# A change to a kernel

A Trainium2 kernel in raw Bass. Each change is traced through the code before it is run; then its result is given, and at the end why.

## The inputs

From the reference program:

~~~python
kernel_name = 'mk_recurrent_d1_jaxref_r2_9564ea'
_drawn_inputs = setup_inputs
def setup_inputs(seed: int=0):
    np.random.seed(seed)
    _w = jnp.asarray
    def _L0_attn_setup():
        import jax, jax.numpy as jnp
        import numpy as np
        D_MODEL = 1024
        N_HEADS = 16
        HEAD_DIM = D_MODEL // N_HEADS
        SCALE = HEAD_DIM ** (-0.5)
        key = jax.random.key(seed)
        ks = jax.random.split(key, 9)
        B, L, D = (4, 2048, D_MODEL)
        s = 1.0 / np.sqrt(D)
        inp = {'x': jax.random.normal(ks[0], (B, L, D), dtype=jnp.float32)}
        inp['Wq'] = jax.random.normal(ks[1], (D, D), dtype=jnp.float32) * s
        inp['bq'] = jnp.zeros((D,), dtype=jnp.float32)
        inp['Wk'] = jax.random.normal(ks[2], (D, D), dtype=jnp.float32) * s
        inp['bk'] = jnp.zeros((D,), dtype=jnp.float32)
        inp['Wv'] = jax.random.normal(ks[3], (D, D), dtype=jnp.float32) * s
        inp['bv'] = jnp.zeros((D,), dtype=jnp.float32)
        inp['Wo'] = jax.random.normal(ks[4], (D, D), dtype=jnp.float32) * s
        inp['bo'] = jnp.zeros((D,), dtype=jnp.float32)
        return inp
    _L0_attn_in = _L0_attn_setup()
    def _L0_ffn_setup():
        import jax, jax.numpy as jnp
        import numpy as np
        E = 8
        K = 2
        CAP = 256
        H = 1024
        F = 4096
        key = jax.random.key(seed)
        ks = jax.random.split(key, 6)
        inp = {'hidden_states': jax.random.normal(ks[0], (2, 512, H), jnp.float32), 'router_w': jax.random.normal(ks[1], (E, H), jnp.float32) * (0.01 / np.sqrt(H)), 'w1': jax.random.normal(ks[2], (F, H), jnp.float32) * (1.0 / np.sqrt(H)), 'b1': jax.random.normal(ks[3], (F,), jnp.float32) * 0.01, 'w2': jax.random.normal(ks[4], (H, F), jnp.float32) * (1.0 / np.sqrt(F)), 'b2': jax.random.normal(ks[5], (H,), jnp.float32) * 0.01}
        return inp
    _L0_ffn_in = _L0_ffn_setup()
    _d = {'L0_attn_x': _L0_attn_in['x'], 'L0_attn_Wq': _L0_attn_in['Wq'], 'L0_attn_bq': _L0_attn_in['bq'], 'L0_attn_Wk': _L0_attn_in['Wk'], 'L0_attn_bk': _L0_attn_in['bk'], 'L0_attn_Wv': _L0_attn_in['Wv'], 'L0_attn_bv': _L0_attn_in['bv'], 'L0_attn_Wo': _L0_attn_in['Wo'], 'L0_attn_bo': _L0_attn_in['bo'], 'L0_ffn_router_w': _L0_ffn_in['router_w'], 'L0_ffn_w1': _L0_ffn_in['w1'], 'L0_ffn_b1': _L0_ffn_in['b1'], 'L0_ffn_w2': _L0_ffn_in['w2'], 'L0_ffn_b2': _L0_ffn_in['b2']}
    _x0 = _d['L0_attn_x']
    _d['L0_attn_x'] = jax.random.normal(jax.random.fold_in(jax.random.key(seed), 1), (4, 1024, 1024), dtype=_x0.dtype)
    del _x0
    return _d
def setup_inputs(seed=0):
    import zlib
    import numpy as np
    out = dict(_drawn_inputs(seed))
    spreads = {'L0_attn_bq': (0.0, 0.432),
     'L0_attn_bk': (0.0, 0.333),
     'L0_attn_bv': (0.0, 0.1),
     'L0_attn_bo': (0.0, 2.0)}
    factors = {'L0_ffn_b1': 8.0, 'L0_ffn_b2': 8.0}
    for name, (base, spread) in spreads.items():
        noise = np.random.default_rng([zlib.crc32(name.encode()), seed]).standard_normal(out[name].shape)
        drawn = base * np.exp(spread * noise) if base else spread * noise
        out[name] = jnp.asarray(drawn.astype(out[name].dtype))
    for name, factor in factors.items():
        out[name] = (out[name] * factor).astype(out[name].dtype)
    return out
~~~

## The kernel

This version passes the check below. Parts that the changes do not touch are left out, as marked.

~~~python
from contextlib import ExitStack
import numpy as np
import concourse.bass as bass
from concourse import mybir
F32 = mybir.dt.float32
F16 = mybir.dt.float16
I32 = mybir.dt.int32
U32 = mybir.dt.uint32
ALU = mybir.AluOpType
ACT = mybir.ActivationFunctionType
AX = mybir.AxisListType
ds = bass.ds
P = 128
TOKENS, D, F = 4096, 1024, 4096
SEQ = 1024
EXPERTS, TOPK, CAPACITY = 8, 2, 256
# ... lines 17 to 19 left out
TILES = TOKENS // P
TOKEN_BLOCKS = TOKENS // 512
SEQ_TILES = SEQ // P
CH = D // P
SLOTS = EXPERTS * CAPACITY
SLOT_TILES = SLOTS // P
BLOCK = 512
BLOCKS = SLOTS // BLOCK
WIDE = SLOTS + P
# ... lines 29 to 40 left out
HI, LO = 0, 1
# ... lines 42 to 46 left out
A_NAMES = ("11", "12", "S2", "S1", "S4", "S3", "22")
# ... lines 48 to 50 left out
DOWN_INTO = (C11, C11, C21, C22, C12, C22, C21)
DOWN_STARTS = (True, True, False, False, False, True, False)
class Chain:
    def __init__(self, eng, sem, base=0):
        self.eng, self.sem, self.base, self.n = eng, sem, base, 0
# ... lines 56 to 58 left out
    def wait(self):
        self.eng.wait_ge(self.sem, self.base + self.n)
# ... lines 61 to 63 left out
def apart(eng):
    eng.nop(nofuse=True)
def build(nc, x, x_t, w_kv, router, w_up, w_down, b_k, b_v, b_q, b_o, b_1, b_2, out):
# ... lines 67 to 69 left out
    xop_dram = nc.dram_tensor("xop_dram", (7, P, 2, 4, BLOCK), F16, kind="Internal").ap()
    xraw_dram = nc.dram_tensor("xraw_dram", (2, P, 2, 4, 2 * BLOCK), F16, kind="Internal").ap()
    up_dram = nc.dram_tensor("up_dram", (2 * GROUPS, 7, P, 2, BLOCK), F16, kind="Internal").ap()
    up_sums = nc.dram_tensor("up_sums", (2 * GROUPS, P, 4, BLOCK), F32, kind="Internal").ap()
    down_sums = nc.dram_tensor("down_sums", (GROUPS, P, 4, 2 * BLOCK), F32, kind="Internal").ap()
# ... lines 75 to 77 left out
    with ExitStack() as ctx:
        def sb(name, shape, dt):
            return ctx.enter_context(nc.sbuf_tensor(name, shape, dt))
        def sem(name):
            return ctx.enter_context(nc.semaphore(name))
        arena = sb("arena", [P, 33 * 1024], F32)
        xnT = sb("xnT", [P, 2, CH, WIDE], F16)
# ... lines 85 to 89 left out
        x_hl = [part(2 + u, 1).bitcast(F16).rearrange("p (h d) -> p h d", h=2) for u in range(2)]
        xT = [part(4 + u, 1).bitcast(F16).rearrange("p (h c t) -> p h c t", h=2, c=CH) for u in range(2)]
        k_raw, k_exp, v_raw = part(6, 1), part(7, 1), part(8, 1)
        kv_hl = part(9, 1).bitcast(F16).rearrange("p (h e) -> p h e", h=2)
# ... lines 94 to 99 left out
        spare = sb("spare", [P, BLOCK], F32)
# ... lines 101 to 120 left out
        X_NAMES = list(X_AT)
# ... lines 122 to 128 left out
        UP_AT = {"11": 0, "12": 1, "22": 2, "S1": 0, "S4": 1, "S2": 2, "S3": 3}
# ... lines 130 to 136 left out
        def stored(eng, units):
            for u in range(3):
                last = [i for i in range(units) if i % 3 == u][-1:]
# ... lines 140 to 168 left out
        iota_i = xnT_f[:, 1024 * CH + 4 * N4 + 1100:1024 * CH + 4 * N4 + 1100 + P].bitcast(I32)
        ones_f = xnT_f[:, 1024 * CH + 4 * N4 + 1300:1024 * CH + 4 * N4 + 1300 + P]
# ... lines 171 to 173 left out
        xt_in = [xnT_f[:, 4 * 1024 * u:4 * 1024 * (u + 1)].rearrange("p (c t) -> p c t", c=CH) for u in range(2)]
        kv_stage = [xnT_f[:, 13824 + 1024 * c:13824 + 1024 * (c + 1)] for c in range(3)] + [part(n, 1) for n in (10, 11, 14, 15)]
        kv_first = part(16, 1).bitcast(F16).rearrange("p (h e) -> p h e", h=2)
        x_hl_third = part(14, 1).bitcast(F16).rearrange("p (h d) -> p h d", h=2)
        ident = sb("ident", [P, P], F16)
        nident = sb("nident", [P, P], F16)
# ... lines 180 to 186 stand in the diff
        rw_sum = sb("rw_sum", [P, EXPERTS], F32)
        routing = sb("routing", [P, 2 * TILES * EXPERTS + 2 * TOPK * TILES], F32)
# ... lines 189 to 193 left out
        bq_c = sb("bq_c", [P, CH], F32)
        b1_c = sb("b1_c", [P, F // P], F32)
        zero_c = sb("zero_c", [P, 1], F16)
        nothing = part(16, 1)[:, 0:BLOCK // 2]
        rw_in = table(0, "p (c e) -> p c e", c=CH, e=EXPERTS)
# ... lines 199 to 208 left out
        rank_kept = sb("rank_kept", [P, TILES + 2], F32)
# ... lines 210 to 217 left out
        bank = [ctx.enter_context(nc.psum_tensor(f"pair{i}", [P, 2 * BLOCK], F32)) for i in range(4)]
# ... lines 219 to 221 left out
        const_ready = sem("const_ready")
# ... lines 223 to 237 left out
        front_done, front_read = sem("front_done"), sem("front_read")
        sum_loaded, sum_stored = [sem(f"sum_loaded{u}") for u in range(3)], [sem(f"sum_stored{u}") for u in range(3)]
        sum_made, root_step = sem("sum_made"), sem("root_step")
# ... lines 241 to 247 stand in the diff
        win_ready, win_stored = sem("win_ready"), sem("win_stored")
        tail_stored = sem("tail_stored")
        x_filled = sem("x_filled")
# ... lines 251 to 334 left out
        def scores(u):
            return bank[2][:, u * BLOCK:(u + 1) * BLOCK]
        def by_token(u):
            n = (BLOCK // P) * (EXPERTS + 1)
            return bank[3][:, u * BLOCK:u * BLOCK + n].rearrange("p (t e) -> p t e", e=EXPERTS + 1)
        TRANSPOSED, KEPT = ((bank[0], bank[1]), (bank[0], bank[0]), (bank[0], bank[0])), (bank[2], bank[3])
        def turned(t, h):
            return 2 * t + h + 1
        def kept_in(t, h):
            return 6 + 2 * t + h + 1
        def split_ready(eng, q):
# ... lines 346 to 356 stand in the diff
                if b >= 2:
                    sp.wait_ge(scores_done if half else xt_half, b - 1)
                c = slice(CH // 2 * half, CH // 2 * (half + 1))
# ... lines 360 to 365 left out
            def load_x(t):
                if t >= 2:
                    sp.wait_ge(kxlo_ready, t - 1)
# ... lines 369 to 402 left out
            pairs = sp.value_load(loops_i[0:1, 0:1], min_val=3, max_val=TILES // 2)
# ... lines 404 to 407 left out
            with sp.Fori(0, tails) as n:
                at_n = nc.s_assert_within(kept + n * P, 0, SLOTS)
                apart(sp)
                sp.dma_start(win_dram[:, :, ds(at_n, P)], no_sums.unsqueeze(1).to_broadcast((P, CH, P)))\
                  .then_inc(tail_stored, 16)
            sp.wait_ge(tail_stored, 16 * tails + 16)
            apart(sp)
            def load_next(t, u):
                sp.wait_ge(kxlo_ready, t + 1)
                apart(sp)
                sp.dma_start(x_in[u], x_tiles[(t + 2) % TILES]).then_inc(kx_loaded[u], 16)
            def store_sums(t, u):
                at = sp.value_load(start_i[0:1, ds(t, 1)], min_val=0, max_val=SLOTS)
                sp.wait_ge(win_ready, t + 2)
# ... lines 422 to 435 stand in the diff
                if a >= US:
                    b = a - US
# ... lines 438 to 440 left out
                src = (up_sums if name[0] == "S" else w_up)[k, :, UP_AT[name], :]
                sp.dma_start(up_at(a), src).then_inc(up_loaded[a % US], 16)
            def load_down_op(d):
# ... lines 444 to 449 left out
                src = (down_sums[n] if name[0] == "T" else w_down[n].rearrange("p (b c) n -> p b (c n)", b=4))
                sp.dma_start(down_stage[d % DS], src[:, DOWN_AT[name], :]).then_inc(down_loaded[d % DS], 16)
# ... lines 452 to 464 left out
            def load_row(src):
                sp.dma_start(b_row, src.to_broadcast((P, D))).then_inc(row_loaded, 16)
# ... lines 467 to 475 left out
                for i in tiles:
                    sp.dma_start(fs(i, half), s_dram[HALF_TILES * half + i]).then_inc(fs_loaded[i], 16)
# ... lines 478 to 492 stand in the diff
            save_up(0, range(7))
            def save_x_sum(i, name):
# ... lines 495 to 535 left out
            for j in range(7):
# ... lines 537 to 543 left out
                for h in (HI, LO):
                    src = (xop_dram[X_NAMES.index(name), :, h] if name[0] == "T"
                           else xraw_dram[c // 4][:, h, :, s:s + BLOCK])
                    sp.dma_start(x_op(name)[:, h], src).then_inc(x_loaded[j], 16)
# ... lines 548 to 581 left out
        def _(pool):
# ... lines 583 to 595 left out
            nc.gpsimd.iota(iota_i, [[1, P]], base=0, channel_multiplier=0)
            nc.gpsimd.iota(meta[:, :, 0], [[P, TILES]], base=0, channel_multiplier=1)
            nc.gpsimd.memset(meta_s[:, :, 0], NO_ROW)
            nc.gpsimd.memset(meta_s[:, :, 1], 0)
            ch.link(nc.gpsimd.memset(ident[:, :], 0.0))
# ... lines 601 to 603 left out
            nc.gpsimd.affine_select(out=before[:, :], in_=ones[:, :], pattern=[[1, P]], compare_op=ALU.is_gt,
                                    fill=0.0, base=0, channel_multiplier=-1)
            ch.link(nc.gpsimd.affine_select(out=ident[:, :], in_=ident[:, :], pattern=[[-1, P]],
# ... lines 607 to 616 stand in the diff
            def load_unit(u):
                kind, n, c = UNITS[u]
                src = w_up[n] if kind == "up" else w_down[n].rearrange("p (b c) n -> p b (c n)", b=4)
                pool.dma_start(unit_at(u), src[:, :, c * (BLOCK // 2):(c + 1) * (BLOCK // 2)]).then_inc(sum_loaded[u % 3], 16)
            def store_unit(u):
                kind, n, c = UNITS[u]
                to = up_sums[n] if kind == "up" else down_sums[n]
                pool.wait_ge(sum_made, 4 * u + 4)
                pool.dma_start(to[:, :, c * (BLOCK // 2):(c + 1) * (BLOCK // 2)], unit_at(u)).then_inc(sum_stored[u % 3], 16)
# ... lines 626 to 653 left out
            pool.wait_ge(front_done, kept_in(2, LO))
            load_unit(1)
            for u in range(in_time):
# ... lines 657 to 663 stand in the diff
            def save_s(n, sums):
                half = n // GROUPS
                for c, added in sums:
                    pool.wait_ge(down_added, 14 * n + added)
                    tile = HALF_TILES * half + PAIRS * (c // 2)
                    e = slice((c % 2) * BLOCK, (c % 2 + 1) * BLOCK)
# ... lines 670 to 676 left out
            for i, n in enumerate((0, 1, 2, 3, 4, 5, 6, 8)):
                if n > FFN_GROUPS - 1:
                    save_s(FFN_GROUPS - 1, FIRST_SUMS + LAST_SUMS)
                for p in range(8):
                    pool.wait_ge(down_done, 28 * n + 4 * min(p, 6) + 4)
                    if p < 4:
                        t = 4 * i + p
                        pool.indirect_dma_start(
                            meta_dram, bass.IndirectOffsetOnAxis(ap=slot_i[:, t:t + 1].bitcast(U32), axis=0),
                            meta[:, t, :], None, bounds_check=SLOTS - 1, oob_is_err=False).then_inc(meta_stored, 16)
# ... lines 687 to 724 left out
        def _(act):
            act.dma_start(rw_in, router).then_inc(router_loaded, 16)
            def copy(dst, src):
                return nc.scalar.activation(dst, src, ACT.Copy)
            def high_wkv(*qs):
                for q in qs:
                    act.wait_ge(wkv_loaded[q % WL], 16 * (q // WL + 1))
                    nc.scalar.activation(wkv[:, q, HI, :], kv_stage[q % WL], ACT.Copy, scale=WS).then_inc(wkv_hi, 1)
            def high_x(u, n, to):
                act.wait_ge(kx_ready, n)
                nc.scalar.activation(to[:, HI, :], x_in[u], ACT.Copy, scale=XS).then_inc(kxhi_ready, 1)
            def copy_scores(b):
                act.wait_ge(scores_done, b + 1)
                if b >= 2:
                    act.wait_ge(logits_done, b - 1)
                copy(by_expert[b % 2], scores(b % 2)).then_inc(scores_read, 1)
# ... lines 741 to 750 stand in the diff
                e = slice(half * BLOCK, (half + 1) * BLOCK)
                nc.scalar.activation(k_exp[:, e], k_raw[:, e], ACT.Exp)
                nc.scalar.activation(k_raw[:, e], k_raw[:, e], ACT.Relu).then_inc(kexp_ready, 1)
            def high_kv(t, half, to):
# ... lines 755 to 764 stand in the diff
            copy_scores(0)
            copy_turned(0, HI)
            copy_turned(0, LO)
# ... lines 768 to 772 left out
            high_x(1, 2, x_hl[1])
            high_wkv(10, 11)
            copy_turned(1, HI)
            copy_scores(2)
            copy_turned(1, LO)
# ... lines 778 to 802 left out
            at = act.value_load(start_i[0:1, 3:4], min_val=0, max_val=SLOTS)
            copy_kept(2, HI, ds(at, P))
            copy_kept(2, LO, ds(at, P))
            high_x(1, 4, x_hl[1])
            act.wait_ge(tables_ready, 3)
            kept = act.value_load(start_i[0:1, TILES + 1:TILES + 2], min_val=0, max_val=SLOTS)
            tails = act.value_load(loops_i[0:1, 1:2], min_val=1, max_val=SLOT_TILES + 1)
            with act.Fori(0, tails) as n:
                at = nc.s_assert_within(kept + n * P, 0, SLOTS)
                for h in (HI, LO):
                    copy(xnT[:, h, :, ds(at, P)], zero_c[:, :].unsqueeze(2).to_broadcast((P, CH, P)))
            copy(act_scratch[:, :], zero_c[:, :]).then_inc(x_filled, 1)
# ... lines 815 to 832 stand in the diff
            tile(3, 1)
            pairs = act.value_load(loops_i[0:1, 0:1], min_val=3, max_val=TILES // 2)
            with act.Fori(2, pairs) as g:
# ... lines 836 to 838 left out
            def high_x_sum(i):
                half, s, c, b = 1 - i // 16, i % 16 // 8, i % 8 // 2, i % 2
                act.wait_ge(xsum_done, X_ORDER.index(i) + 1)
                nc.scalar.activation(x_sum(half, s, b)[:, HI, c, :], out_bank(2 * c + b), ACT.Copy).then_inc(xsum_hi, 1)
            def high_up(k, j):
# ... lines 844 to 849 left out
                nc.scalar.activation(up_ring(j)[:, HI, :], up_at(a), ACT.Copy, scale=WM).then_inc(up_hi, 1)
# ... lines 851 to 860 left out
            def keep_product(k, i, dst, j):
                act.wait_ge(up_done, 7 * k + j + 1)
                src = chain_bank(k)
                nc.scalar.activation(dst, in_rows(src), ACT.Copy).then_inc(copy_ready, 1)
# ... lines 865 to 889 left out
            def value(k, i):
# ... lines 891 to 893 left out
                if name == "21":
# ... lines 895 to 897 left out
                    src = chain_bank(k)
                else:
                    act.wait_ge(quad_sum, 4 * k + {"11": 1, "22": 3, "12": 4}[name])
                    src = g_block(name)
                col = f_chunk(k, name)
                if is_attention(k // 2):
                    a = 4 * attention_quad(k) + i
                    to = ("S2", "S1")[i % 2]
                    if i < 2:
                        if k:
                            act.wait_ge(g_lo, made_count(k - 1, to))
# ... lines 909 to 1024 left out
            def down(n):
                half = n // GROUPS
                last = n % GROUPS == GROUPS - 1
# ... lines 1028 to 1056 left out
        @block.vector
        def _(dve):
# ... lines 1059 to 1065 stand in the diff
            nc.vector.tensor_reduce(rw_chunks[:, :, :], rw_in.rearrange("p c e -> p e c"),
                                    AX.X, ALU.add).then_inc(zeros_ready, 1)
            dve.wait_ge(const_ready, 1)
            nc.vector.tensor_copy(iota[:, :], iota_i)
            nc.vector.tensor_reduce(meet.unsqueeze(2), ident[:, :].rearrange("p (i r) -> p r i", r=GROUP)[:, 0:EXPERTS + 1, :],
                                    AX.X, ALU.add).then_inc(zeros_ready, 1)
            own = Chain(dve, dve_route)
            def stats_x(u, n, loaded):
# ... lines 1074 to 1089 left out
                for i in range(3):
# ... lines 1091 to 1095 left out
                    last = i == 2
                    nc.vector.scalar_tensor_tensor(rstd[u][:, :] if last else y, a, 1.5, y, ALU.add, ALU.mult)\
                      .then_inc(rstd_ready if last else root_step, 1)
# ... lines 1099 to 1103 left out
            def low_x(u, n, to):
                dve.wait_ge(kxhi_ready, n)
                nc.vector.scalar_tensor_tensor(to[:, LO, :], x_in[u], XS, to[:, HI, :],
                                               ALU.mult, ALU.subtract).then_inc(kxlo_ready, 1)
# ... lines 1108 to 1135 left out
            def read_k(t, half):
                dve.wait_ge(proj_done, 4 * t + half + 1)
# ... lines 1138 to 1145 left out
            def read_v(t, half):
                e = half_row(half)
                dve.wait_ge(proj_done, 4 * t + 2 + half + 1)
                nc.vector.scalar_tensor_tensor(v_raw[:, e], out_bank(2 + half), INV_XW, bv_row[:, e],
                                               ALU.mult, ALU.add).then_inc(proj_read, 1)
            def times_k(t, half):
# ... lines 1152 to 1154 left out
                nc.vector.tensor_tensor(v_raw[:, e], v_raw[:, e], k_exp[:, e], ALU.mult).then_inc(kv_ready, 1)
            def low_kv(t, half, to):
                e = half_row(half)
                dve.wait_ge(kvhi_ready, 2 * t + half + 1)
                nc.vector.scalar_tensor_tensor(to[:, LO, e], v_raw[:, e], KVS, to[:, HI, e],
                                               ALU.mult, ALU.subtract).then_inc(kvlo_ready, 1)
# ... lines 1161 to 1230 left out
            own.link(nc.vector.tensor_copy(rank[:, 0:TILES], out_bank(6)[:, 0:TILES]))
            own.link(nc.vector.scalar_tensor_tensor(rank_kept[:, 0:TILES], rank[:, 0:TILES], 1.0, kept,
# ... lines 1233 to 1239 stand in the diff
            times_k(1, 1)
            last_tile, count = small[:, 5, :], small[:, 6, :]
# ... lines 1242 to 1246 left out
            own.link(nc.vector.scalar_tensor_tensor(last_tile, tile_kept, 0.0, iota[:, 1:TILES + 1],
# ... lines 1248 to 1260 left out
            own.link(nc.vector.tensor_scalar(loops_f[:, 1:2], run_kept[:, TILES - 1:TILES], -1.0, float(SLOTS),
                                             ALU.mult, ALU.add))
            own.link(nc.vector.tensor_scalar(count[:, 0:SLOT_TILES + 1], iota[:, 0:SLOT_TILES + 1], float(P),
# ... lines 1264 to 1267 left out
            own.link(nc.vector.scalar_tensor_tensor(start, start, -float(NO_ROW), kept, ALU.add, ALU.mult))
            own.link(nc.vector.tensor_scalar(start, start, float(NO_ROW), None, ALU.add))
# ... lines 1270 to 1277 stand in the diff
                for c in range(2):
                    ins = nc.vector.scalar_tensor_tensor(
# ... lines 1280 to 1307 stand in the diff
                for half in range(2):
                    low_kv(t, half, kv_hl)
            dve.wait_ge(front_done, kept_in(0, LO))
# ... lines 1311 to 1315 left out
            low_kv(1, 0, kv_hl)
            low_kv(1, 1, kv_hl)
            phi_k(2, 0)
# ... lines 1319 to 1336 stand in the diff
            times_k(2, 0)
            times_k(2, 1)
            low_kv(2, 0, kv_hl)
            low_kv(2, 1, kv_hl)
            tile(3, 1, 1)
            pairs = dve.value_load(loops_i[0:1, 0:1], min_val=3, max_val=TILES // 2)
            with dve.Fori(2, pairs) as g:
                for u in range(2):
                    tile(2 * g + u, u, g)
            def low_x_sum(i):
                half, s, c, b = 1 - i // 16, i % 16 // 8, i % 8 // 2, i % 2
                dve.wait_ge(xsum_hi, X_ORDER.index(i) + 1)
                to = x_sum(half, s, b)
                nc.vector.scalar_tensor_tensor(to[:, LO, c, :], out_bank(2 * c + b), 1.0, to[:, HI, c, :],
                                               ALU.mult, ALU.subtract).then_inc(xsum_lo, 1)
# ... lines 1352 to 1358 stand in the diff
                nc.vector.scalar_tensor_tensor(up_ring(j)[:, LO, :], up_at(a), WM, up_ring(j)[:, HI, :],
                                               ALU.mult, ALU.subtract).then_inc(up_w[j], 16)
            def low_down(n, j):
                d = 7 * n + j
                dve.wait_ge(down_hi, d + 1)
                nc.vector.scalar_tensor_tensor(down_ring[:, j, :, LO, :], down_stage[d % DS].rearrange("p (c n) -> p c n", c=2),
                                               WM, down_ring[:, j, :, HI, :], ALU.mult, ALU.subtract).then_inc(down_w[j], 16)
# ... lines 1366 to 1440 left out
            def low_g(k, name):
                dve.wait_ge(g_hi, made_count(k, name))
                to = g_ops[:, A_NAMES.index(name), k % 2, :, :]
                nc.vector.scalar_tensor_tensor(to[:, LO, :], g_block(name), CS if is_attention(k // 2) else HS,
                                               to[:, HI, :], ALU.mult, ALU.subtract).then_inc(g_lo, 1)
            def add_down(n, j, h):
                dve.wait_ge(down_done, 28 * n + 4 * j + 2 * h + 2)
                half, w, c = n // GROUPS, n % GROUPS, DOWN_INTO[j]
                to = acc[:, 2 * h:2 * h + 2, c, :]
                src = down_banks(j, h)[:, :].rearrange("p (t e) -> p t e", t=2)
# ... lines 1451 to 1466 left out
            def last_add(j, t):
                dve.wait_ge(down_done, 28 * LAST + 14 * (t // 2) + 2 * j + t % 2 + 1)
                dve.wait_ge(down_added, last_at(j, t) - 1)
                to = acc[:, t, DOWN_INTO[j], :]
                nc.vector.scalar_tensor_tensor(to, down_banks(j, t // 2)[:, (t % 2) * BLOCK:(t % 2 + 1) * BLOCK], 1.0 / (CS * WM),
                                               to, ALU.mult, ALU.add).then_inc(down_added, 1)
# ... lines 1473 to 1484 left out
            def quad(k):
# ... lines 1486 to 1488 left out
                last = k % (2 * GROUPS) == 2 * GROUPS - 1
# ... lines 1490 to 1550 left out
            def down(n):
                half = n // GROUPS
                last = n % GROUPS == GROUPS - 1
# ... lines 1554 to 1649 left out
        def _(pe):
            mm = nc.tensor.matmul
# ... lines 1652 to 1657 left out
            def half_scores(b, half):
# ... lines 1659 to 1662 left out
                scores_by_expert(u, range(CH // 2 * half, CH // 2 * (half + 1))).then_inc(scores_done if half else xt_half, 1)
            def scores_by_token(b):
# ... lines 1665 to 1667 left out
                for t in range(BLOCK // P):
                    ins = mm(by_token(u)[:, t, :], by_expert[u][:, t * P:(t + 1) * P], meet, start=True, stop=True)
                ins.then_inc(logits_done, 1)
            def turn(t, h, src):
                for c in range(CH):
# ... lines 1673 to 1681 stand in the diff
                e = slice((n % 2) * BLOCK, (n % 2 + 1) * BLOCK)
                for c in chunks:
                    for i, (a, b) in enumerate(PASSES):
                        ins = mm(out_bank(n), xT[u][:, a, c, :], wkv[:, (n // 2) * CH + c, b, e],
                                 start=(c == first and i == 0), stop=(c == last and i == 2), skip_group_check=True)
                if c == last:
                    ins.then_inc(proj_done, 1)
            def arriving(v, *chunks, first=0):
                for c in chunks:
                    split_ready(pe, CH * v + c)
                    for n in (2 * v, 2 * v + 1):
                        project_chunks(0, n, (c,), first=first)
# ... lines 1694 to 1701 left out
            mm(out_bank(7)[:, 0:EXPERTS], ones_f, rw_chunks[:, :, 0], start=True, stop=True).then_inc(sums_w_done, 1)
            half_scores(0, 1)
            pe.wait_ge(const_ready, 1)
            pe.wait_ge(kxhi_ready, 1)
            turn(0, HI, x_hl[0])
            pe.wait_ge(kxlo_ready, 1)
# ... lines 1708 to 1710 left out
            pe.wait_ge(front_read, turned(0, LO))
# ... lines 1712 to 1723 left out
            pe.wait_ge(front_read, turned(1, HI))
            pe.wait_ge(kxlo_ready, 2)
# ... lines 1726 to 1730 left out
            pe.wait_ge(front_read, turned(1, LO))
# ... lines 1732 to 1765 left out
            mm(out_bank(4), before[:, :], picks, start=True, stop=True)
            mm(out_bank(5), ones[:, :], picks, start=True, stop=True).then_inc(places_ready, 1)
            pe.wait_ge(front_read, turned(2, HI))
            pe.wait_ge(kxlo_ready, 3)
            turn(2, LO, x_hl_third)
            project_chunks(1, 2, range(7, CH))
            pe.wait_ge(proj_read, 4 + 4)
            project_chunks(1, 3, range(CH))
            pe.wait_ge(front_read, turned(2, LO))
            project_chunks(0, 0, range(0, 3))
            pe.wait_ge(kept_ready, 1)
            pe.wait_ge(logits_read, TOKEN_BLOCKS + 2)
# ... lines 1778 to 1833 stand in the diff
            pe.wait_ge(front_read, kept_in(2, LO))
            pe.wait_ge(tables_ready, 4)
            pe.wait_ge(kvlo_ready, 4)
# ... lines 1837 to 1859 stand in the diff
                for u in range(2):
                    tile(2 * g + u, u)
            def x_sum_product(i):
# ... lines 1863 to 1867 left out
                for m, (name, plus) in enumerate(terms):
                    cc, at = (0 if name[0] == "1" else 4) + c, 2 * BLOCK * half + (BLOCK if name[1] == "2" else 0)
                    for h in (HI, LO):
                        ins = mm(out_bank(2 * c + b), (ident if plus else nident)[:, :], xnT[:, h, cc, at:at + BLOCK],
# ... lines 1872 to 1879 stand in the diff
            for i in X_ORDER[4:6]:
                x_sum_product(i)
            pe.wait_ge(kvlo_ready, 4 * pairs + 2)
# ... lines 1883 to 1889 stand in the diff
                if k == 2 * GROUPS:
# ... lines 1891 to 1895 left out
                for c in range(4):
                    for a, b in PASSES:
                        ins = mm(out_to, w[:, a, c * P:(c + 1) * P], x_in_op[:, b, c, :],
# ... lines 1899 to 2019 left out
~~~

## The check

Each version is built for the chip and then run in the instruction-level simulator with its race detector on. The run must end, and the outputs must be finite and agree with the reference within bounds. A version can fail by a data race, a semaphore race, a deadlock, NaN or inf, wrong values, a read of memory that it has not written, or a refusal by the build. The simulator fills memory that was never written with NaN and refuses most reads of bytes that still belong to an earlier tile.

## Change 1, to the kernel above

~~~diff
--- before.py
+++ after.py
@@ -180,7 +180,7 @@
         before = xnT_f[:, 13568:13568 + P // 2].bitcast(F16)
         ones = xnT_f[:, 13632:13632 + P // 2].bitcast(F16)
         iota = spare[:, 0:P]
-        select = [spare[:, P * (u + 1):P * (u + 2)].bitcast(F16).rearrange("p (w t) -> p w t", w=2) for u in range(2)]
+        select = [spare[:, P * (u + 1):P * (u + 1) + P // 2].bitcast(F16) for u in range(2)]
         upto = [spare[:, P * 3 + P // 2 * u:P * 3 + P // 2 * (u + 1)].bitcast(F16) for u in range(2)]
         rw_f = xnT_f[:, 16896:16896 + CH * GROUP].rearrange("p (c e) -> p c e", c=CH)
         no_sums = xnT_f[:, 17152:17152 + P]
@@ -241,7 +241,7 @@
         kx_loaded = [sem(f"kx_loaded{u}") for u in range(2)]
         stats_ready, var_ready, rstd_ready = (sem(n) for n in ("stats_ready", "var_ready", "rstd_ready"))
         kx_ready, kxhi_ready, kxlo_ready = sem("kx_ready"), sem("kxhi_ready"), sem("kxlo_ready")
-        stage_done, stage_dve, stage_act = sem("stage_done"), sem("stage_dve"), sem("stage_act")
+        kv_summed, sums_read, rows_turned = sem("kv_summed"), sem("sums_read"), sem("rows_turned")
         proj_done, proj_read = sem("proj_done"), sem("proj_read")
         kexp_ready, phik_ready = sem("kexp_ready"), sem("phik_ready")
         kv_ready, kvhi_ready, kvlo_ready = sem("kv_ready"), sem("kvhi_ready"), sem("kvlo_ready")
@@ -346,11 +346,8 @@
             eng.wait_ge(wkv_ready, q + 1)
         def all_chunks(pair):
             return pair[:, :].rearrange("p (c t) -> p c t", c=CH)
-        def read_selected(copy, u, s, pair, at, signal):
-            c = slice(4 * (s % 2), 4 * (s % 2) + 4)
-            both = bank[pair][:, :].rearrange("p (c w t) -> p c w t", c=4, w=2)
-            copy(xT[u][:, s // 2, c, :], both[:, :, 0, :])
-            copy(xnT[:, s // 2, c, at], both[:, :, 1, :]).then_inc(signal, 1)
+        def kept_bank(u, h):
+            return bank[2 + u] if h else bank[3 - u]
         @block.sync
         def _(sp):
             def load_xt(b, half):
@@ -422,14 +419,27 @@
                 sp.wait_ge(win_stored, 16 * t + 32)
                 apart(sp)
                 sp.dma_start(win_dram[:, :, ds(at, P)], window[u]).then_inc(win_stored, 16)
+            def turn_rows(t, u):
+                sp.wait_ge(kxlo_ready, t + 1)
+                apart(sp)
+                sp.wait_ge(kv_summed, t - 1)
+                apart(sp)
+                sp.dma_start(xT[u][:, :, :, :].rearrange("p h c t -> p (h c) t"),
+                             x_hl[u][:, :, :].rearrange("p h d -> p (h d)"), transpose=True).then_inc(rows_turned, 16)
+            turn_rows(3, 1)
+            load_next(3, 1)
             store_sums(1, 1)
-            load_next(3, 1)
             store_sums(2, 0)
+            turn_rows(4, 0)
             store_sums(3, 1)
+            load_next(4, 0)
             with sp.Fori(2, pairs) as g:
                 for u in range(2):
-                    load_next(2 * g + u, u)
+                    turn_rows(2 * g + u + 1, 1 - u)
                     store_sums(2 * g + u, u)
+                    load_next(2 * g + u + 1, 1 - u)
+            sp.wait_ge(rows_turned, 32 * pairs)
+            apart(sp)
             def load_up_op(a):
                 k, j = a // 7 % (2 * GROUPS), a % 7
                 name = UP_A[j]
@@ -478,15 +488,14 @@
             sp.wait_ge(proj_done, 8 * pairs)
             for a in range(US):
                 load_up_op(a)
-            sp.wait_ge(stage_act, 4 * pairs + 2)
-            sp.wait_ge(stage_dve, 6 * pairs + 2)
+            sp.wait_ge(front_read, kept_in(2 * pairs, LO))
             for c, at, n in ((0, 0, BLOCK), (4, 0, 2 * BLOCK)):
                 for h in (HI, LO):
                     sp.dma_start(xraw_dram[c // 4][:, h, :, 0:n], xnT[:, h, c:c + 4, 2 * BLOCK + at:2 * BLOCK + at + n])\
                       .then_inc(xraw_saved if c else x11_saved, 16)
             last = 2 * pairs
             at = sp.value_load(start_i[0:1, ds(last, 1)], min_val=0, max_val=SLOTS)
-            sp.wait_ge(stage_dve, 6 * pairs + 3)
+            sp.wait_ge(sums_read, 2 * pairs)
             sp.wait_ge(win_stored, 16 * last + 32)
             apart(sp)
             sp.dma_start(win_dram[:, :, ds(at, P)], window[0]).then_inc(sums_stored, 16)
@@ -607,10 +616,7 @@
                                             compare_op=ALU.not_equal, fill=1.0, base=0,
                                             channel_multiplier=1))
             nc.gpsimd.affine_select(out=nident[:, :], in_=nident[:, :], pattern=[[-1, P]],
-                                    compare_op=ALU.not_equal, fill=-1.0, base=0, channel_multiplier=1)
-            for u in range(2):
-                last = nc.gpsimd.tensor_copy(select[u][:, 0, :], ident[:, :])
-            last.then_inc(const_ready, 1)
+                                    compare_op=ALU.not_equal, fill=-1.0, base=0, channel_multiplier=1).then_inc(const_ready, 1)
             pool.dma_start(meta_dram.rearrange("(p t) c -> p t c", p=P), meta_s[:, :, :]).then_inc(meta_filled, 16)
             def unit_at(u):
                 return late_sums if u >= len(UNITS) - LATE_UNITS else sum_ring[u % 3]
@@ -657,7 +663,7 @@
                 make_unit(u)
                 if u + 2 < in_time:
                     if u == 0:
-                        pool.wait_ge(stage_done, 10)
+                        pool.wait_ge(kv_summed, 1)
                     else:
                         pool.wait_ge(sum_stored[(u - 1) % 3], 16 * ((u - 1) // 3 + 1))
                     load_unit(u + 2)
@@ -741,10 +747,10 @@
             def copy_turned(t, h):
                 act.wait_ge(front_done, turned(t, h))
                 copy(xT[t % 2][:, h, :, :], all_chunks(TRANSPOSED[t][h])).then_inc(front_read, 1)
-            def copy_kept(t, h, at):
+            def copy_kept(t, h, at, src=None):
                 act.wait_ge(front_done, kept_in(t, h))
                 apart(act)
-                copy(xnT[:, h, :, at], all_chunks(KEPT[h])).then_inc(front_read, 1)
+                copy(xnT[:, h, :, at], all_chunks(src or KEPT[h])).then_inc(front_read, 1)
             def exp_k(t, half):
                 act.wait_ge(proj_read, 4 + 4 * t + half + 1)
                 act.wait_ge(kv_ready, 2 * t + half + 1)
@@ -755,10 +761,6 @@
                 act.wait_ge(kv_ready, 2 + 2 * t + half + 1)
                 e = slice(half * BLOCK, (half + 1) * BLOCK)
                 nc.scalar.activation(to[:, HI, e], v_raw[:, e], ACT.Copy, scale=KVS).then_inc(kvhi_ready, 1)
-            def read_even(t, u, s, at):
-                act.wait_ge(stage_done, 5 * t + 4 + 1 + s + 1)
-                apart(act)
-                read_selected(copy, 1 - u, s, 2 + (u + 1 + s) % 2, ds(at, P), stage_act)
             high_wkv(0, 1)
             high_x(0, 1, x_hl[0])
             high_wkv(2)
@@ -815,18 +817,18 @@
             act.wait_ge(x_filled, 1)
             exp_k(2, 1)
             at = act.value_load(start_i[0:1, 4:5], min_val=0, max_val=SLOTS)
-            read_even(2, 0, 0, at)
-            read_even(2, 0, 2, at)
+            copy_kept(3, HI, ds(at, P), kept_bank(0, HI))
+            copy_kept(3, LO, ds(at, P), kept_bank(0, LO))
             high_x(0, 5, x_hl[0])
-            act.wait_ge(stage_done, 15)
+            act.wait_ge(kv_summed, 2)
             high_kv(2, 0, kv_hl)
             high_kv(2, 1, kv_hl)
             def tile(t, u):
                 exp_k(t, 0)
                 at = act.value_load(start_i[0:1, ds(t + 2, 1)], min_val=0, max_val=SLOTS)
-                read_even(t, u, 0, at)
+                copy_kept(t + 1, HI, ds(at, P), kept_bank(u, HI))
                 exp_k(t, 1)
-                read_even(t, u, 2, at)
+                copy_kept(t + 1, LO, ds(at, P), kept_bank(u, LO))
                 high_x(u, t + 3, x_hl[u])
                 high_kv(t, 0, kv_hl)
                 high_kv(t, 1, kv_hl)
@@ -1059,7 +1061,7 @@
             nc.vector.memset(nothing, 0.0).then_inc(zeros_ready, 1)
             scratch = [small[:, 0, n:n + 1] for n in range(TILES)]
             for i, (s, n) in enumerate(((logits_read, 2), (proj_read, 4), (win_stored, 48), (tail_stored, 16),
-                         (kv_ready, 2), (stage_dve, 3), (kvlo_ready, 2), (stage_act, 6), (stage_done, 9))):
+                         (kv_ready, 2), (kvlo_ready, 2), (rows_turned, 32))):
                 nc.vector.memset(scratch[i], 0.0).then_inc(s, n)
             dve.wait_ge(router_loaded, 16)
             nc.vector.tensor_copy(rw_f[:, :, 0:EXPERTS], rw_in).then_inc(zeros_ready, 1)
@@ -1233,7 +1235,7 @@
                                                     ALU.add, ALU.mult))
             own.link(nc.vector.tensor_scalar(rank_kept[:, 0:TILES], rank_kept[:, 0:TILES], -1.0, None, ALU.add))
             def kept_columns(u, col):
-                return nc.vector.tensor_scalar(select[u][:, 1, :], iota[:, :], rank_kept[:, ds(col, 1)], None,
+                return nc.vector.tensor_scalar(select[u][:, :], iota[:, :], rank_kept[:, ds(col, 1)], None,
                                                ALU.is_equal)
             for u in range(2):
                 kept_columns(u, u).then_inc(select_ready, 1)
@@ -1270,8 +1272,8 @@
             nc.vector.tensor_copy(slot_i[:, :], start)
             def places(u, t):
                 return nc.vector.tensor_scalar(upto[u][:, :], iota[:, :], rank[:, ds(t, 1)], None, ALU.is_ge)
-            def sums(u, t, n, last=False, steps=1):
-                dve.wait_ge(stage_done, n + 1)
+            def sums(u, t, last=False):
+                dve.wait_ge(kv_summed, t)
                 dve.wait_ge(win_stored, 16 * t + 16)
                 dve.wait_ge(win_ready, t + 1)
                 w = window[u]
@@ -1280,28 +1282,22 @@
                         w[:, 4 * c:4 * c + 4, :],
                         bank[2 + u][:, c * BLOCK:(c + 1) * BLOCK].rearrange("p (c s) -> p c s", c=4), 1.0 / KVS,
                         carry[:, 4 * c:4 * c + 4].unsqueeze(2).to_broadcast((P, 4, P)), ALU.mult, ALU.add)
-                ins.then_inc(stage_dve, steps)
+                ins.then_inc(sums_read, 1)
                 if not last:
-                    dve.wait_ge(stage_dve, 3 * t + 3)
+                    dve.wait_ge(sums_read, t)
                     nc.vector.tensor_scalar(carry[:, :], w[:, :, P - 1], go_on[:, ds(t, 1)], None, ALU.mult)\
                       .then_inc(win_ready, 1)
-            def read_odd(t, u, s, at):
-                dve.wait_ge(stage_done, 5 * t + 4 + 1 + s + 1)
-                read_selected(nc.vector.tensor_copy, 1 - u, s, 2 + (u + 1 + s) % 2, ds(at, P), stage_dve)
             def tile(t, u, g):
                 read_k(t, 0)
-                sums(u, t, 5 * t + 4)
-                at = dve.value_load(start_i[0:1, ds(t + 2, 1)], min_val=0, max_val=SLOTS)
+                sums(u, t)
                 stats_x(u, t + 3, 16 * g + 32)
                 read_k(t, 1)
-                read_odd(t, u, 1, at)
                 norm_x(u, t + 2, t + 3)
                 kept_columns(u, t + 2)
                 places(u, t)
                 phi_k(t, 0)
                 phi_k(t, 1)
                 low_x(u, t + 3, x_hl[u])
-                read_odd(t, u, 3, at)
                 for half in range(2):
                     read_v(t, half)
                     times_k(t, half)
@@ -1319,18 +1315,14 @@
             stats_x(0, 5, 48)
             dve.wait_ge(front_done, kept_in(1, LO))
             kept_columns(1, 3)
-            sums(1, 1, 9, steps=3)
+            sums(1, 1)
             read_k(2, 1)
             low_x(1, 4, x_hl[1])
-            sums(0, 2, 14, steps=3)
+            sums(0, 2)
             phi_k(2, 1)
             read_v(2, 0)
-            dve.wait_ge(x_filled, 1)
-            at = dve.value_load(start_i[0:1, 4:5], min_val=0, max_val=SLOTS)
-            read_odd(2, 0, 1, at)
             norm_x(0, 4, 5)
             places(0, 2)
-            read_odd(2, 0, 3, at)
             kept_columns(0, 4)
             low_x(0, 5, x_hl[0])
             read_v(2, 1)
@@ -1352,7 +1344,7 @@
             last = 2 * pairs
             for i in X_ORDER[:4]:
                 low_x_sum(i)
-            sums(0, last, 10 * pairs + 4, last=True)
+            sums(0, last, last=True)
             def low_up(k, j):
                 a = split_up(k, j)
                 dve.wait_ge(up_hi, a + 1)
@@ -1673,9 +1665,9 @@
                     ins = mm(TRANSPOSED[t][h][:, c * P:(c + 1) * P], src[:, h, c * P:(c + 1) * P], ident[:, :],
                              start=True, stop=True)
                 ins.then_inc(front_done, 1)
-            def keep_x(t, h, src):
+            def keep_x(t, h, src, u, to=None):
                 for c in range(CH):
-                    ins = mm(KEPT[h][:, c * P:(c + 1) * P], src[:, h, c * P:(c + 1) * P], select[t % 2][:, 1, :],
+                    ins = mm((to or KEPT[h])[:, c * P:(c + 1) * P], src[:, h, c * P:(c + 1) * P], select[u][:, :],
                              start=True, stop=True)
                 ins.then_inc(front_done, 1)
             def project_chunks(u, n, chunks, first=0, last=CH - 1):
@@ -1778,56 +1770,46 @@
             mm(out_bank(6)[:, 0:TILES], before[:, :], kept_h[:, :], start=True, stop=True)
             mm(out_bank(7)[:, 0:TILES], ones[:, :], kept_h[:, :], start=True, stop=True).then_inc(ranks_ready, 1)
             project_chunks(0, 0, range(3, CH))
-            def select_x(u, s, pair):
-                for c in range(4):
-                    cc = 4 * (s % 2) + c
-                    ins = mm(bank[pair][:, c * 2 * P:(c + 1) * 2 * P], x_hl[u][:, s // 2, cc * P:(cc + 1) * P],
-                             select[u][:, :, :].rearrange("p w t -> p (w t)"), start=True, stop=True)
-                ins.then_inc(stage_done, 1)
             def project(u, t, n):
                 pe.wait_ge(proj_read, 4 * t + n + 1)
                 project_chunks(u, n, range(CH))
-            def sum_kv(u, par, src=kv_hl, steps=1):
+            def sum_kv(u, par, src=kv_hl):
                 for c in range(CH):
                     for h in (HI, LO):
                         ins = mm(bank[2 + u][:, c * P:(c + 1) * P], src[:, h, c * P:(c + 1) * P], upto[par][:, :],
                                  start=(h == HI), stop=(h == LO))
-                ins.then_inc(stage_done, steps)
+                ins.then_inc(kv_summed, 1)
             def tile(t, u):
-                pe.wait_ge(stage_act, 2 * t + 2)
-                pe.wait_ge(stage_dve, 3 * t + 2)
+                pe.wait_ge(rows_turned, 16 * t)
                 project(u, t, 0)
                 pe.wait_ge(kvlo_ready, 2 * t + 2)
+                pe.wait_ge(front_read, kept_in(t, HI))
                 sum_kv(u, 1 - u)
                 pe.wait_ge(kxlo_ready, t + 2)
-                for s in range(4):
-                    if s == 1:
-                        project(u, t, 1)
-                        pe.wait_ge(stage_dve, 3 * t + 3)
-                    if s == 2:
-                        pe.wait_ge(stage_act, 2 * t + 3)
-                    if s == 3:
-                        project(u, t, 2)
-                        pe.wait_ge(stage_dve, 3 * t + 4)
-                    select_x(1 - u, s, 2 + (u + 1 + s) % 2)
+                pe.wait_ge(front_read, kept_in(t, LO))
+                keep_x(t + 1, HI, x_hl[1 - u], 1 - u, kept_bank(u, HI))
+                project(u, t, 1)
+                pe.wait_ge(sums_read, t)
+                keep_x(t + 1, LO, x_hl[1 - u], 1 - u, kept_bank(u, LO))
+                project(u, t, 2)
                 project(u, t, 3)
             pe.wait_ge(select_ready, 1)
-            keep_x(0, HI, x_hl[0])
-            keep_x(0, LO, x_hl[0])
+            keep_x(0, HI, x_hl[0], 0)
+            keep_x(0, LO, x_hl[0], 0)
             project_chunks(0, 1, range(0, 2))
             pe.wait_ge(select_ready, 2)
             pe.wait_ge(front_read, kept_in(0, HI))
-            keep_x(1, HI, x_hl[1])
+            keep_x(1, HI, x_hl[1], 1)
             project_chunks(0, 1, range(2, 3))
             pe.wait_ge(front_read, kept_in(0, LO))
-            keep_x(1, LO, x_hl[1])
+            keep_x(1, LO, x_hl[1], 1)
             project_chunks(0, 1, range(3, 4))
             pe.wait_ge(select_ready, 3)
             pe.wait_ge(front_read, kept_in(1, HI))
-            keep_x(2, HI, x_hl_third)
+            keep_x(2, HI, x_hl_third, 0)
             project_chunks(0, 1, range(4, 5))
             pe.wait_ge(front_read, kept_in(1, LO))
-            keep_x(2, LO, x_hl_third)
+            keep_x(2, LO, x_hl_third, 0)
             project_chunks(0, 1, range(5, CH))
             pe.wait_ge(proj_read, 4 + 7)
             project_chunks(0, 2, range(0, 1))
@@ -1837,23 +1819,17 @@
             sum_kv(1, 0, src=kv_first)
             project_chunks(0, 2, range(1, 2))
             pe.wait_ge(kvlo_ready, 6)
-            sum_kv(0, 1, steps=5)
+            sum_kv(0, 1)
             project_chunks(0, 2, range(2, CH))
             pe.wait_ge(proj_read, 4 + 8)
             project_chunks(0, 3, range(0, 1))
             pe.wait_ge(kxlo_ready, 4)
-            pe.wait_ge(stage_dve, 6)
-            select_x(1, 0, 3)
+            pe.wait_ge(sums_read, 1)
+            keep_x(3, HI, x_hl[1], 1, kept_bank(0, HI))
             project_chunks(0, 3, range(1, 2))
-            pe.wait_ge(stage_dve, 9)
-            select_x(1, 1, 2)
-            project_chunks(0, 3, range(2, 3))
-            pe.wait_ge(stage_act, 7)
-            select_x(1, 2, 3)
-            project_chunks(0, 3, range(3, 5))
-            pe.wait_ge(stage_dve, 10)
-            select_x(1, 3, 2)
-            project_chunks(0, 3, range(5, CH))
+            pe.wait_ge(sums_read, 2)
+            keep_x(3, LO, x_hl[1], 1, kept_bank(0, LO))
+            project_chunks(0, 3, range(2, CH))
             tile(3, 1)
             pairs = pe.value_load(loops_i[0:1, 0:1], min_val=3, max_val=TILES // 2)
             with pe.Fori(2, pairs) as g:
@@ -1872,8 +1848,7 @@
                                  start=(s == 0 and m == 0 and h == HI),
                                  stop=(m == len(terms) - 1 and h == LO), skip_group_check=True)
                 ins.then_inc(xsum_done, 1)
-            pe.wait_ge(stage_dve, 6 * pairs + 2)
-            pe.wait_ge(stage_act, 4 * pairs + 2)
+            pe.wait_ge(front_read, kept_in(2 * pairs, LO))
             for i in range(4):
                 pe.wait_ge(proj_read, 8 * pairs + (2, 2, 3, 4)[i])
                 x_sum_product(i)
@@ -1883,7 +1858,7 @@
             sum_kv(0, 1)
             for i in X_ORDER[6:]:
                 if i == 4:
-                    pe.wait_ge(stage_dve, 6 * pairs + 3)
+                    pe.wait_ge(sums_read, 2 * pairs)
                 x_sum_product(i)
             def product(k, j, out_to, first):
                 pe.wait_ge(up_w[j], 16 * (k + 1))
~~~

### Trace

1. The diff in order.
   - `select[u]` shrinks to a 128-wide F16 tile inside `spare`.
   - `stage_done/dve/act` become `kv_summed`, `sums_read`, `rows_turned`.
   - `read_selected` gives way to `kept_bank` over bank pairs 2 and 3.
   - SP gains `turn_rows`, a DMA transpose from `x_hl[u]` to `xT[u]`; `load_next` moves one tile ahead, and a `rows_turned` wait follows the loop.
   - SP's tail waits become `front_read` and `sums_read`.
   - Pool drops its copies into `select` and waits on `kv_summed`.
   - ACT's `read_even` becomes `copy_kept(t+1, ...)`.
   - DVE loses `read_odd`, and the preset increments change.
   - PE's `select_x` becomes `keep_x` on `front_done`; the tail waits are renamed.

2. `select` and `upto`. `spare[:, P*(u+1):P*(u+1)+P//2]` bitcast to F16 is [128,128], at words 128..191 and 256..319; `upto` starts at 384, so nothing overlaps. Are the columns for tile t+2 written too early? `kept_columns(u, t+2)` follows `sums(u,t)`, which waits `kv_summed` ≥ t; PE issues that sum after `keep_x(t)`, the last reader of `select[u]`, and matmuls complete in order. PE reads the new columns after `kxlo_ready` ≥ t+3, raised by the later `low_x`. The start has the same shape: `kept_columns(1,3)` sits behind `kept_in(1, LO)`, `kept_columns(0,4)` behind `sums(0,2)`.

3. Counts. `front_done`: six turns, then 7..12 for tiles 0 to 2, 13 and 14 for tile 3; `kept_in(3,HI)` = 6+6+0+1 = 13 agrees. `kv_summed` is 1 after `kv_first`, 2 after `sum_kv(0,1)`, then t in tile t and 2*pairs in the tail. `sums_read` matches it. Pool's old value 10 was 9 preset plus the first sum, now 1. `rows_turned` starts at 32; tile 3 brings 48 = 16*3; tiles 3..2*pairs add 16*(2*pairs-2), ending at 32*pairs. All agree.

4. Can two transposes fill one `rows_turned` wait? `turn_rows(4)` waits `kv_summed` ≥ 3, which PE raises only after `rows_turned` ≥ 48. The full count of one transpose therefore arrives before the next is issued. The same chain holds through the last trip, t = 2*pairs. That also keeps one transpose in flight at a time from SP. The Trainium skill's DMA page asks for serialization between transposing streams; an ordinary DMA beside one needs nothing.

5. Transpose operands: F16, 128 partitions, SBUF to SBUF, issued from SP, [128,2048] into [128,16,128]. The DMA page's dtype, partition and issuing-engine terms are met. `xT[1]` for tile 3 is written after `kv_summed` ≥ 2, past PE's tile-1 projections; `xT[0]` for tile 4 after `kv_summed` ≥ 3, past tile 2's `project_chunks(0, 3, range(2, CH))`. `x_hl[u]` is overwritten by `high_x(u, t+3, ...)` only after `copy_kept(t+1, LO)`, which follows PE's wait for the transpose of tile t.

6. PSUM. In tile 3 (u=1), `sum_kv` writes bank[3], which held tile 3's HI: `front_read` ≥ `kept_in(t, HI)` precedes it. HI of tile 4 goes to bank[2], which held LO of tile 3: `kept_in(t, LO)` precedes it. LO of tile 4 goes to bank[3] after `sums_read` ≥ 3. Tile 4 mirrors this. At the start, `kept_in(2, LO)` precedes both sums, and `sums_read` 1 and 2 precede the two halves of `keep_x(3)`. No two engines share a bank here.

7. Does removing `read_even` free `kv_hl` early? `high_kv(t, ...)` now stands behind `copy_kept(t+1, LO)`, which needs `keep_x(t+1)`, issued after `sum_kv` of that tile. The start waits `kv_summed` ≥ 2. The overlapping `xnT` column writes all sit on ACT's queue now, each tile's ordered after the one before through PE's `front_read` waits and the `front_done` that `copy_kept` waits for, and the zero fill precedes those from tile 3 on through `x_filled`.

8. Deadlock. `turn_rows(3)` needs `kxlo_ready` 4 and `kv_summed` 2, neither needing a later SP store: `sums(1,1)` and `sums(0,2)` need `win_stored` 32 and 48, preset. `sums(1,3)` needs 64, from `store_sums(1,1)`, which SP reaches after `load_next(3,1)`. `turn_rows(4)` needs `kv_summed` 3, from PE after transpose 3. In the loop, DVE tile t needs `load_next(t)`, issued behind `store_sums(t-1)`. No cycle appears.

9. Loop ends of `load_next`. Formerly the loop ran `load_next(2 * g + u, u)`, so t = 4..2*pairs-1. Now SP runs 3 and 4 ahead, then `load_next(2 * g + u + 1, 1 - u)`, so t = 5..2*pairs. The last is new: g = pairs-1, u = 1 gives `load_next(2*pairs, 0)`, an additional load into `x_in[0]`. Its wait, `kxlo_ready` ≥ 2*pairs+1, is met, since DVE ends at 2*pairs+2.

10. Who waits for that load? It increments `kx_loaded[0]`. DVE's `stats_x(u, t + 3, 16 * g + 32)` in tile t consumes `load_next(t)`, and DVE's last t is 2*pairs-1. The final load for u=0 consumed there is t = 2*pairs-2. The old total had no further increment, so no unchanged wait can demand the new one. The added `sp.wait_ge(rows_turned, 32 * pairs)` covers the extra transpose only. The DMA page states that DMAs on one queue are not ordered in completion.

11. Does anything touch those bytes afterwards? The definition of `x_in` is left out; `x_hl` begins at `part(2 + u, 1)`, so the first two arena parts are its probable place. After the loop come `load_up_op`, the FFN rings and the accumulators; their placement is left out as well. With a 132 KiB arena beside an `xnT` of about 68 KiB, reuse of those parts is very likely. The kernel adding a post-loop wait for `xT` points the same way. A 4 KiB-per-partition write that nothing awaits then races with the next owner.

12. Weighing: counts, banks and slots close. The unmatched `load_next(2*pairs, 0)` is certain to be issued and unawaited; whether its bytes are reused rests on left-out lines. The likeliest first failure is a data race between this DMA write and a later access to the reused arena bytes.

Verdict before the run: it fails with a data race (chance of passing: 33 in 100).

### Result

The version passed the check.

## Why change 1 passed

A near version failed with a semaphore race:

~~~text
SemaphoreRace: SP (I-248) increments semaphore 160:rows_turned from 32 to 48 and is not ordered after PE (I-19569)'s wait for it >= 32, which can be met by SP (I-211) (incremented it to 32) and also by this update: on hardware the wait may pass after either.
~~~

From that version to this one:

~~~diff
--- before.py
+++ after.py
@@ -422,5 +422,6 @@
             def turn_rows(t, u):
                 sp.wait_ge(kxlo_ready, t + 1)
-                sp.wait_ge(proj_done, 4 * t - 4)
+                apart(sp)
+                sp.wait_ge(kv_summed, t - 1)
                 apart(sp)
                 sp.dma_start(xT[u][:, :, :, :].rearrange("p h c t -> p (h c) t"),
@@ -438,5 +439,5 @@
                     store_sums(2 * g + u, u)
                     load_next(2 * g + u + 1, 1 - u)
-            sp.wait_ge(rows_turned, 32 * pairs - 32)
+            sp.wait_ge(rows_turned, 32 * pairs)
             apart(sp)
             def load_up_op(a):
@@ -1061,5 +1062,5 @@
             scratch = [small[:, 0, n:n + 1] for n in range(TILES)]
             for i, (s, n) in enumerate(((logits_read, 2), (proj_read, 4), (win_stored, 48), (tail_stored, 16),
-                         (kv_ready, 2), (kvlo_ready, 2))):
+                         (kv_ready, 2), (kvlo_ready, 2), (rows_turned, 32))):
                 nc.vector.memset(scratch[i], 0.0).then_inc(s, n)
             dve.wait_ge(router_loaded, 16)
@@ -1780,5 +1781,5 @@
                 ins.then_inc(kv_summed, 1)
             def tile(t, u):
-                pe.wait_ge(rows_turned, 16 * t - 32)
+                pe.wait_ge(rows_turned, 16 * t)
                 project(u, t, 0)
                 pe.wait_ge(kvlo_ready, 2 * t + 2)
~~~

The easiest place to break is `rows_turned`, a single counter shared by every transpose. In the near version `turn_rows(t, u)` waited on `proj_done` at `4 * t - 4`. For t = 5 that is 16, reached when tile 3's projections end, before PE's tile-4 wait at `16 * t - 32` = 32. The message fits: that version has no preset, so the transposes for tiles 3, 4 and 5 bring the count to 16, 32 and 48. The increment from 32 to 48 is tile 5's and the one that reached 32 is tile 4's. The other wait of `turn_rows(5)`, `kxlo_ready` at 6, is met by `low_x` in DVE's tile 3, so nothing put the third increment after PE's wait or after the increment that reached 32.

The passing version waits `sp.wait_ge(kv_summed, t - 1)`. For t = 5 that needs 4, which `sum_kv` raises inside tile 4, after `pe.wait_ge(rows_turned, 16 * t)` has passed at 64. Each later transpose is thus issued only after PE's wait for the one before. The new preset of 32 and PE's shift from `16 * t - 32` to `16 * t` only move the numbers.

The deciding rule is the message's: an increment that can also meet a wait must be ordered after that wait, or after the increments that the wait counted. The Trainium skill's DMA page gives the chip-side reason: two DMAs in flight on one semaphore let early engine completions of the later one fill the count of the earlier. The pass itself settles nothing about a chip.

The trace in hindsight. Steps 11 and 12 went wrong. Step 9 is a correct count: `load_next(2 * g + u + 1, 1 - u)` ends with an additional `load_next(2*pairs, 0)`. Step 11 then made it a race because reuse of the `x_in` bytes was "very likely", with neither the definition of `x_in` nor a later access to those bytes in print, and step 12 rested the forecast on that. Step 10's "no unchanged wait can demand the new one" holds, since the version before passed without that increment; but a load that nothing awaits is not yet a data race.

The passing version does issue this load. The run reported no race on it; whether anything else orders it, or its bytes are touched again, is not printed. The post-loop wait on `rows_turned` concerns `xT` and is no evidence about `x_in`.

Step 4 had already asked the right question and closed it with `kv_summed`. With steps 2 to 8 closing too, the printed code, `sp.wait_ge(kv_summed, t - 1)` against PE's order in `tile`, supported a pass.

To carry over. When DMAs in a loop share one completion semaphore and a consumer waits for each count in turn, not only for the total, check that each issue waits on the previous DMA's completion or on something the consumer raises after its wait for the previous count, not only on earlier work of that consumer. An unawaited load can be called a data race only once a second access to its bytes, not ordered with it, is shown.
